# A change to a kernel

A Trainium2 kernel in raw Bass. Each change is traced through the code before it is run; then its result is given, and at the end why.

## The inputs

From the reference program:

~~~python
kernel_name = 'mk_recurrent_d1_jaxref_r8_bffde0'
_drawn_inputs = setup_inputs
def setup_inputs(seed: int=0):
    np.random.seed(seed)
    _w = jnp.asarray
    def _L0_attn_setup():
        import jax, jax.numpy as jnp
        import numpy as np
        from jax.scipy.special import logsumexp
        B, L, E = (2, 128, 128)
        H, D = (8, 64)
        N_ITERS = 20
        key = jax.random.key(seed)
        ks = jax.random.split(key, 5)
        s_in = 1.0 / np.sqrt(E)
        s_out = 1.0 / np.sqrt(H * D)
        return {'x': jax.random.normal(ks[0], (B, L, E), jnp.float32), 'Wq': jax.random.normal(ks[1], (E, H * D), jnp.float32) * s_in, 'bq': jnp.zeros((H * D,), jnp.float32), 'Wk': jax.random.normal(ks[2], (E, H * D), jnp.float32) * s_in, 'bk': jnp.zeros((H * D,), jnp.float32), 'Wv': jax.random.normal(ks[3], (E, H * D), jnp.float32) * s_in, 'bv': jnp.zeros((H * D,), jnp.float32), 'Wo': jax.random.normal(ks[4], (H * D, E), jnp.float32) * s_out, 'bo': jnp.zeros((E,), jnp.float32)}
    _L0_attn_in = _L0_attn_setup()
    def _L0_ffn_setup():
        import jax, jax.numpy as jnp
        import numpy as np
        B, N, D = (4, 256, 128)
        SPARSITY = 0.01
        key = jax.random.key(seed)
        k1, k2, k3 = jax.random.split(key, 3)
        x = jax.random.normal(k1, (B, N, D), dtype=jnp.float32)
        spatial = jax.random.normal(k2, (D, D), dtype=jnp.float32) * 0.02
        freq = jnp.fft.fft(spatial, axis=-1)
        k = int(D * SPARSITY)
        mag = jnp.abs(freq)
        kth = jax.lax.top_k(mag, k)[0][:, -1:]
        w_sparse = jnp.where(mag >= kth, freq, 0.0 + 0j)
        bias = jax.random.normal(k3, (D,), dtype=jnp.float32) * 0.01
        return {'x': x, 'w_freq_real': jnp.real(w_sparse).astype(jnp.float32), 'w_freq_imag': jnp.imag(w_sparse).astype(jnp.float32), 'bias': bias}
    _L0_ffn_in = _L0_ffn_setup()
    _d = {'L0_attn_x': _L0_attn_in['x'], 'L0_attn_Wq': _L0_attn_in['Wq'], 'L0_attn_bq': _L0_attn_in['bq'], 'L0_attn_Wk': _L0_attn_in['Wk'], 'L0_attn_bk': _L0_attn_in['bk'], 'L0_attn_Wv': _L0_attn_in['Wv'], 'L0_attn_bv': _L0_attn_in['bv'], 'L0_attn_Wo': _L0_attn_in['Wo'], 'L0_attn_bo': _L0_attn_in['bo'], 'L0_ffn_w_freq_real': _L0_ffn_in['w_freq_real'], 'L0_ffn_w_freq_imag': _L0_ffn_in['w_freq_imag'], 'L0_ffn_bias': _L0_ffn_in['bias']}
    _x0 = _d['L0_attn_x']
    _d['L0_attn_x'] = jax.random.normal(jax.random.fold_in(jax.random.key(seed), 1), (2, 1024, 128), dtype=_x0.dtype)
    del _x0
    return _d
def setup_inputs(seed=0):
    import zlib
    import numpy as np
    out = dict(_drawn_inputs(seed))
    spreads = {'L0_attn_bq': (0.0, 0.8),
     'L0_attn_bk': (0.0, 0.8),
     'L0_attn_bv': (0.0, 0.342),
     'L0_attn_bo': (0.0, 0.351)}
    factors = {'L0_ffn_bias': 8.0}
    for name, (base, spread) in spreads.items():
        noise = np.random.default_rng([zlib.crc32(name.encode()), seed]).standard_normal(out[name].shape)
        drawn = base * np.exp(spread * noise) if base else spread * noise
        out[name] = jnp.asarray(drawn.astype(out[name].dtype))
    for name, factor in factors.items():
        out[name] = (out[name] * factor).astype(out[name].dtype)
    return out
~~~

## The kernel

This version passes the check below.

~~~python
from contextlib import ExitStack
import math
import concourse.bass as bass
from concourse import mybir
F32 = mybir.dt.float32
F16 = mybir.dt.float16
BF16 = mybir.dt.bfloat16
ACT = mybir.ActivationFunctionType
ALU = mybir.AluOpType
AX = mybir.AxisListType
P = 128
B, L, E = 2, 1024, 128
H, D = 8, 64
NT = L // P
NM = B * H
ITERS = 20
HALF = ITERS // 2
EPS = 1e-5
SCALE = 1.0 / math.sqrt(D)
SHIFT = 14 * math.log(2.0)
G = 4
GW = P // G
HALF_L = L // 2
A_ROW = D
def high_halves(ap):
    return ap.bitcast(BF16)[:, 1::2]
def gated_sinkhorn_attention(nc, a, q_hi, q_lo, k_hi, k_lo, v_dram, o_dram, g_dram, out):
    with ExitStack() as ctx:
        def sb(name, shape, dt=F32):
            return ctx.enter_context(nc.sbuf_tensor(name, shape, dt))
        def sem(name):
            return ctx.enter_context(nc.semaphore(name))
        k_jp = [sb(f"k_jp{s}", [P, NT, 2, L], F16) for s in range(3)]
        k_ip = [sb(f"k_ip{s}", [P, 2, NT, L], F16) for s in range(3)]
        q_main, q_ext = sb("q_main", [P, L], F16), sb("q_ext", [P, L], F16)
        k_main, k_ext = sb("k_main", [P, L], F16), sb("k_ext", [P, L], F16)
        vals = sb("vals", [P, NT * D])
        vals_bf = sb("vals_bf", [P, 3, NT * D], BF16)
        blocks = sb("blocks", [P, 2 * NT * GW])
        vec = {(s, side): sb(f"vec_{side}{s}", [P, NT * 3]) for s in range(3) for side in "uv"}
        ident = sb("ident", [P, P], F16)
        neg_max = sb("neg_max", [P, NT], F16)
        ps_mv = {r: ctx.enter_context(nc.psum_tensor(f"ps_{r}", [P, 512], F32)) for r in "XY"}
        ps_log = [ctx.enter_context(nc.psum_tensor(f"ps_log{i}", [P, 2, 512], F32)) for i in range(2)]
        ps_row = ctx.enter_context(nc.psum_tensor("ps_row", [P, 2, 512], F32))
        init, ident_zero = sem("init"), sem("ident_zero")
        qk_in, v_in, o_out = sem("qk_in"), sem("v_in"), sem("o_out")
        mv_done = {r: sem(f"mv_done_{r}") for r in "XY"}
        chain = {r: sem(f"chain_{r}") for r in "XY"}
        vec_ready = {r: sem(f"vec_ready_{r}") for r in "XY"}
        log_ready, rows_done = sem("log_ready"), sem("rows_done")
        max_ready, neg_ready, bias_ready = sem("max_ready"), sem("neg_ready"), sem("bias_ready")
        row_ps, row_ready = sem("row_ps"), sem("row_ready")
        turned = sem("turned")
        exp_done, lo_done = sem("exp_done"), sem("lo_done")
        v0_exp, v0_step, v0_ready = sem("v0_exp"), sem("v0_step"), sem("v0_ready")
        w_step, w_copied, w_ready = sem("w_step"), sem("w_copied"), sem("w_ready")
        av_mm, av_sum = sem("av_mm"), sem("av_sum")
        o_ready = sem("o_ready")
        x_in, c_in, w_in = [sem(f"x_in{b}") for b in range(B)], sem("c_in"), sem("w_in")
        qk_w_in = sem("qk_w_in")
        const_ready, ln_step, var_ready, std_ready = sem("const_ready"), sem("ln_step"), sem("var_ready"), sem("std_ready")
        w_mm, w_hi, w_out = sem("w_mm"), sem("w_hi"), sem("w_out")
        stored_first, stored, stored_v = sem("stored_first"), sem("stored"), [sem(f"stored_v{b}") for b in range(B)]
        v_mm, v_out, v_sum = sem("v_mm"), sem("v_out"), sem("v_sum")
        sig_done, g_done = sem("sig_done"), sem("g_done")
        e_in, e_ident = sem("e_in"), sem("e_ident")
        e_turned, e_copied = sem("e_turned"), sem("e_copied")
        e_mm, e_read = sem("e_mm"), sem("e_read")
        e_step, e_out, e_written = sem("e_step"), sem("e_out"), sem("e_written")
        block = ctx.enter_context(nc.Block())
        def o_stage(s):
            return k_ip[s][:, 0, 0, :].bitcast(F32)
        def k_stage(s, buf):
            width = P // 2
            at = (NT - 2 + buf) * width
            return k_ip[s][:, :, :, :].rearrange("p h t n -> p (h t) n").bitcast(F32)[:, :, at:at + width]
        def flat(k, dt=F32):
            names = "p t h n -> p (t h n)"
            return k[:, :, :, :].rearrange(names).bitcast(dt) if dt != F16 else k[:, :, :, :].rearrange(names)
        T = B * NT
        taken = [0]
        def piece(n):
            taken[0] += n
            return flat(k_ip[2])[:, taken[0] - n:taken[0]]
        i_x = flat(k_jp[0])[:, 0:T * E].rearrange("p (t e) -> p t e", e=E)
        i_sq = flat(k_jp[0])[:, T * E:2 * T * E].rearrange("p (t e) -> p t e", e=E)
        i_hl = {n: flat(k, F16).rearrange("p (h c t) -> p h c t", h=2, c=H // 2) for n, k in (("q", k_jp[1]), ("k", k_ip[1]))}
        i_v = flat(k_jp[2]).rearrange("p (t n) -> p t n", t=T)
        i_xT = piece(B * L)
        i_w = {"v": piece(H * D)}
        i_b = {"q": piece(H // 2), "k": piece(H // 2), "v": piece(H * D), "gate": piece(E)}
        i_y = piece(T * E).rearrange("p (t e) -> p t e", e=E)
        mean, var, rstd = piece(T), piece(T), piece(T)
        eps = piece(1)
        i_sig = flat(k_ip[2])[:, taken[0]:taken[0] + T * E].rearrange("p (t e) -> p t e", e=E)
        i_w["q"], i_w["k"] = piece(H * D), piece(H * D)
        w_re, w_im, d_cos, d_sin, neg_sin, a_re, a_im, gate_map, i_id = (piece(P) for _ in range(9))
        BANKS = 4
        def qk(pair, b):
            return [("qk", n, pair, 2 * b + c) for n in "qk" for c in range(2)]
        FIRST = [("turn", 0), ("turn", 1)] + qk(0, 0)
        MIDDLE = qk(1, 0) + qk(2, 0)
        LATER = [("turn", 2), ("turn", 3)] + qk(3, 0) + \
                [("fourier", 0), ("fourier", 1), ("fourier", 2)] + [i for pair in range(H // 2) for i in qk(pair, 1)] + \
                [("gate", c) for c in range(T // 4)]
        ITEMS = FIRST + MIDDLE + LATER
        def items_after(n):
            first = len(FIRST) + len(MIDDLE) + n + max(n - NT, 0)
            return range(first, first + (1 if n < NT else 2) if n < 2 * NT else len(ITEMS))
        def item_bank(i):
            return (ps_mv["X"][:, :], ps_row[:, 0, :], ps_mv["Y"][:, :], ps_row[:, 1, :])[i % BANKS]
        N_STORED = 16 * (2 * (B * H - 2) + 1)
        e_o = k_jp[1][:, :, :, :].rearrange("p t h n -> p (t h n)").bitcast(F32).rearrange("p (t n) -> p t n", t=B * NT)
        spare = k_ip[1][:, :, :, :].rearrange("p h t n -> p (h t n)").bitcast(F32)
        e_x, e_g, e_y = (spare[:, i * B * L:(i + 1) * B * L].rearrange("p (t e) -> p t e", e=E) for i in range(3))
        spare = spare[:, 3 * B * L:]
        e_wo, e_bo = spare[:, 0:H // 2 * E].rearrange("p (c e) -> p c e", e=E), spare[:, H // 2 * E:H // 2 * E + E]
        e_oT = spare[:, H // 2 * E + E:H // 2 * E + E + 2 * 512].rearrange("p (b n) -> p b n", b=2)
        e_id = spare[:, H // 2 * E + E + 2 * 512:H // 2 * E + E + 2 * 512 + P]
        UNITS = [[(t, c) for c in range(4)] for t in range(NT)] + [[(t, c) for c in range(3)] for t in range(NT, 2 * NT)] + \
                [[(t + i, 3) for i in range(4)] for t in (NT, NT + 4)]
        GROUP = [u // 4 for u in range(2 * NT)] + [4, 5]
        EARLY = 2 * NT
        def o_view(R):
            if isinstance(R, int) and R - 2 >= STORED:
                h = R - 2 - H
                return e_o[:, NT:2 * NT, h * D:(h + 1) * D]
            return None
        def vec3(s, side):
            return vec[s, side][:, :].rearrange("p (t c) -> p t c", c=3)
        def maxima(s, t):
            return vec3(slot(s + 1), "u")[:, t, 1]
        def vec_bf(s, side):
            return vec[s, side][:, :].bitcast(BF16).rearrange("p (t c two) -> p t c two", c=3, two=2)[:, :, :, 1]
        def slot(m_mod):
            return m_mod % 3
        def count(role, R, it, half):
            first = 2 * HALF * (R - 1) if role == "X" else 2 * HALF * R
            return first + 2 * it + half
        def role_slot(role, s):
            return slot(s + 2) if role == "X" else slot(s)
        def wait(eng, semaphore, value):
            if not isinstance(value, int) or value > 0:
                eng.wait_ge(semaphore, value)
        def rounds(eng, one_round):
            one_round(0, 0, False, True, True, False)
            one_round(1, 1, True, True, True, False)
            with eng.Fori(0, 4) as t:
                for c in range(3):
                    one_round(t * 3 + (2 + c), (2 + c) % 3, True, True, True, True)
            one_round(14, 14 % 3, True, True, True, True)
            one_round(15, 0, True, True, False, True)
            one_round(16, 1, True, False, False, True)
            one_round(17, 2, False, False, False, True)
        @block.tensor
        def _(pe):
            def product(role, R, s, it, half):
                n = count(role, R, it, half)
                ms = role_slot(role, s)
                wait(pe, vec_ready[role], n)
                if isinstance(it, int) and it == 0 and half == 0:
                    if role == "X":
                        pe.wait_ge(vec_ready["Y"], 2 * HALF * R)
                    else:
                        pe.wait_ge(v0_ready, NT * (R + 1))
                        pe.wait_ge(exp_done, 2 * NT * (R + 1))
                        pe.wait_ge(lo_done, NT * (R + 1) - 1)
                if isinstance(it, int) and it == 0 and half == 1 and role == "Y":
                    pe.wait_ge(turned, 16 * NT * (R + 1))
                w = vec_bf(ms, "v" if half == 0 else "u")
                for pair in range(NT // 2):
                    for h in range(2):
                        if isinstance(it, int) and (role, it, half, pair, h) == ("Y", 0, 0, NT // 2 - 1, 1):
                            pe.wait_ge(lo_done, NT * (R + 1))
                        for odd in range(2):
                            t = 2 * pair + odd
                            k = k_jp[ms][:, t, h, :] if half == 0 else k_ip[ms][:, h, t, :]
                            for run in range(2):
                                moving = k.rearrange("p (b c r q) -> p r c b q", c=2, r=2, q=GW)[:, run]
                                if odd:
                                    moving = moving[:, ::-1]
                                g = GW * (2 * odd + run)
                                last = nc.tensor.matmul(ps_mv[role][g:g + 3, :], w[:, t, :], moving,
                                                        start=(pair == 0 and h == 0), stop=(pair == NT // 2 - 1 and h == 1))
                last.then_inc(mv_done[role], 1)
            def row_logits(m, t):
                pe.wait_ge(qk_in, 112 * (m + 1))
                wait(pe, exp_done, 2 * NT * m)
                wait(pe, rows_done, NT * m + t)
                for f in range(2):
                    for buf, q in ((0, q_main[0:D, bass.ts(t, P)]), (1, q_ext[D:P, bass.ts(t + 1, P)])):
                        ins = nc.tensor.matmul(ps_log[buf][:, f, :], q, k_main[buf * D:(buf + 1) * D, f * HALF_L:(f + 1) * HALF_L],
                                               start=True, stop=True)
                        if f == 1:
                            ins.then_inc(log_ready, 1)
            def column_logits(m, t, buf):
                pe.wait_ge(row_ready, m + 1)
                if isinstance(m, int) and m == 1:
                    pe.wait_ge(v_out, 2)
                if not isinstance(t, int) or t >= 2:
                    pe.wait_ge(exp_done, 2 * (NT * m + t - 1))
                for f in range(2):
                    cols = slice(f * HALF_L, (f + 1) * HALF_L)
                    nc.tensor.matmul(ps_log[buf][:, f, :], k_main[:, bass.ts(t, P)], q_main[:, cols], start=True, stop=False)
                    last = nc.tensor.matmul(ps_log[buf][:, f, :], k_ext[0:A_ROW + 1, bass.ts(t, P)], q_ext[0:A_ROW + 1, cols],
                                            start=False, stop=True)
                last.then_inc(log_ready, 1)
            def shifts_as_row(m):
                pe.wait_ge(neg_ready, m + 1)
                for t in range(NT):
                    last = nc.tensor.matmul(ps_row[A_ROW:A_ROW + 1, t // 4, (t % 4) * P:(t % 4 + 1) * P], neg_max[:, t:t + 1],
                                            ident[:, :], start=True, stop=True)
                last.then_inc(row_ps, 1)
            def values(R, s, c):
                if c == 0:
                    pe.wait_ge(w_ready, R - 1)
                if c >= 2:
                    pe.wait_ge(av_sum, 4 * (R - 2) + c - 1)
                k = k_jp[slot(s + 1)]
                for i in range(2):
                    for t in range(NT):
                        for h in range(2):
                            last = nc.tensor.matmul(ps_row[:, c % 2, i * 3 * D:(i + 1) * 3 * D],
                                                    k[:, t, h, (2 * c + i) * P:(2 * c + i + 1) * P],
                                                    vals_bf[:, :, t * D:(t + 1) * D],
                                                    start=(t == 0 and h == 0), stop=(t == NT - 1 and h == 1))
                last.then_inc(av_mm, 1)
            def turn_heads(u):
                if u == 0:
                    pe.wait_ge(e_in, 16 * (STORED + 4))
                    pe.wait_ge(e_ident, 2)
                if u == EARLY:
                    pe.wait_ge(o_ready, NM)
                if u >= 2:
                    pe.wait_ge(e_copied, u - 1)
                for i, (t, c) in enumerate(UNITS[u]):
                    last = nc.tensor.transpose(ps_log[0][:, u % 2, i * P:(i + 1) * P], e_o[:, t, c * P:(c + 1) * P], e_id)
                last.then_inc(e_turned, 1)
            def heads_times_wo(u):
                c_out = GROUP[u]
                pe.wait_ge(e_copied, u + 1)
                if c_out >= 2:
                    pe.wait_ge(e_read, c_out - 1)
                for i, (t, c) in enumerate(UNITS[u]):
                    alone = u >= EARLY
                    last = nc.tensor.matmul(ps_log[1][:, c_out % 2, (t % 4) * P:(t % 4 + 1) * P], e_oT[:, u % 2, i * P:(i + 1) * P],
                                            e_wo[:, c, :], start=(alone or i == 0), stop=(alone or i == len(UNITS[u]) - 1))
                last.then_inc(e_mm, 1)
            def input_item(i):
                bank, item = item_bank(i), ITEMS[i]
                before = {"turn": -1, "gate": ITEMS.index(("fourier", 2)), "qk": ITEMS.index(("turn", item[-1])) if item[0] == "qk" else -1,
                          "fourier": i - 1 if item[1] == 2 else -1}[item[0]]
                if max(before, i - BANKS) >= 0:
                    pe.wait_ge(w_out, max(before, i - BANKS) + 1)
                if item[0] == "turn":
                    pe.wait_ge(ln_step, LN_STEPS * (item[1] + 1))
                    for j in range(4):
                        last = nc.tensor.transpose(bank[:, j * P:(j + 1) * P], i_x[:, 4 * item[1] + j, :], i_id)
                elif item[0] == "qk":
                    _, n, pair, c = item
                    last = nc.tensor.matmul(bank[:, :], i_w[n][:, pair * P:(pair + 1) * P], i_xT[:, c * 512:(c + 1) * 512], start=True, stop=True)
                elif item[0] == "fourier":
                    first, second = ((w_re, d_cos), (w_im, d_sin)), ((w_im, d_cos), (w_re, neg_sin))
                    (l0, r0), (l1, r1) = (first, second, ((a_re, d_cos), (a_im, neg_sin)))[item[1]]
                    nc.tensor.matmul(bank[:, 0:P], l0, r0, start=True, stop=False)
                    last = nc.tensor.matmul(bank[:, 0:P], l1, r1, start=False, stop=True)
                elif item[0] == "gate":
                    for j in range(4):
                        t = 4 * item[1] + j
                        last = nc.tensor.matmul(bank[:, j * P:(j + 1) * P], i_xT[:, t * P:(t + 1) * P], gate_map, start=True, stop=True)
                last.then_inc(w_mm, 1)
            def project_values(t, bank):
                pe.wait_ge(v_out, t + 1)
                nc.tensor.matmul(ps_row[:, bank, :], i_xT[:, bass.ts(t, P)], i_w["v"], start=True, stop=True).then_inc(v_mm, 1)
            pe.wait_ge(const_ready, 3)
            for i in range(len(FIRST)):
                if i == 2:
                    pe.wait_ge(qk_w_in, 16 * 4)
                input_item(i)
            for i in range(len(FIRST), len(FIRST) + len(MIDDLE)):
                input_item(i)
            pe.wait_ge(c_in, 64)
            pe.wait_ge(const_ready, 4)
            pe.wait_ge(w_in, 16 * 3)
            pe.wait_ge(init, INIT)
            for t in range(NT):
                if t % 2 == 0:
                    row_logits(0, t)
                for i in items_after(t):
                    input_item(i)
            shifts_as_row(0)
            for t in range(NT):
                column_logits(0, t, t % 2)
                for i in items_after(NT + t):
                    input_item(i)
            for i in items_after(2 * NT):
                input_item(i)
            pe.wait_ge(w_out, len(ITEMS))
            def one_round(R, s, has_x, has_y, builds, finishes):
                m = R + 1
                def step(it, after=lambda slot_no: None):
                    for half in range(2):
                        if has_y:
                            product("Y", R, s, it, half)
                        after(2 * half)
                        if has_x:
                            product("X", R, s, it, half)
                        after(2 * half + 1)
                rows_at = ROWS_AT if has_x else ROWS_AT_ALONE
                def between(it, n):
                    at = 4 * it + n
                    if finishes and at in VALUES_AT:
                        values(R, s, VALUES_AT.index(at))
                    if builds and at in rows_at:
                        row_logits(m, 2 * rows_at.index(at))
                    if builds and at == SHIFT_AT:
                        shifts_as_row(m)
                for it in range(BUILD_IT):
                    step(it, lambda n: between(it, n))
                if builds:
                    if isinstance(R, int) and R == 0:
                        for t in range(NT):
                            step(BUILD_IT + t, lambda n: project_values(2 * t + n // 2, n // 2) if n % 2 else
                                 column_logits(m, t, t % 2) if n == 0 else None)
                        return
                    with pe.Fori(0, NT // 2) as i:
                        for j in range(2):
                            step(i * 2 + (BUILD_IT + j), lambda n: column_logits(m, i * 2 + j, j) if n == 0 else None)
                elif has_y:
                    with pe.Fori(BUILD_IT, HALF) as it:
                        step(it)
                elif has_x:
                    def output_unit(it, n):
                        if n % 2 == 0:
                            u = 2 * (it - BUILD_IT) + n // 2
                            turn_heads(u)
                            if u:
                                heads_times_wo(u - 1)
                    for it in range(BUILD_IT, HALF):
                        step(it, lambda n: output_unit(it, n))
                    heads_times_wo(EARLY - 1)
            rounds(pe, one_round)
            for u in (EARLY, EARLY + 1):
                turn_heads(u)
            for u in (EARLY, EARLY + 1):
                heads_times_wo(u)
        @block.vector
        def _(dve):
            nc.vector.memset(k_ext[A_ROW:A_ROW + 1, :], 1.0).then_inc(init, 1)
            def factor(role, R, s, it, half):
                n = count(role, R, it, half)
                side = "u" if half == 0 else "v"
                ms = role_slot(role, s)
                v, bf = vec3(ms, side), vec_bf(ms, side)
                tiles = blocks[:, :].rearrange("p (c b r) -> p c b r", c=2, b=NT)
                low, high = slice(0, P // 2), slice(P // 2, P)
                done = CHAIN * n
                dve.wait_ge(mv_done[role], n + 1)
                nc.vector.transpose(blocks[:, :].rearrange("p (b r) -> p b r", r=GW), ps_mv[role][:, :].rearrange("p (b q) -> p b q", q=GW))\
                    .then_inc(chain[role], 1)
                dve.wait_ge(chain[role], done + 1)
                nc.vector.tensor_copy(tiles[low, 0, :, 3:6], tiles[high, 1, :, 0:3]).then_inc(chain[role], 1)
                nc.vector.tensor_copy(tiles[high, 0, :, 3:6], tiles[low, 1, :, 0:3]).then_inc(chain[role], 1)
                dve.wait_ge(chain[role], done + 3)
                nc.vector.reduce_sum(v[:, :, 1], tiles[:, 0, :, 0:6], axis=AX.X).then_inc(chain[role], 1)
                dve.wait_ge(chain[role], done + 4)
                nc.vector.reciprocal(v[:, :, 0], v[:, :, 1]).then_inc(chain[role], 1)
                dve.wait_ge(chain[role], done + 5)
                nc.vector.tensor_tensor(v[:, :, 1], v[:, :, 0], bf[:, :, 0], ALU.subtract).then_inc(chain[role], 1)
                dve.wait_ge(chain[role], done + 6)
                nc.vector.tensor_tensor(v[:, :, 2], v[:, :, 1], bf[:, :, 1], ALU.subtract).then_inc(vec_ready[role], 1)
            def row_max(m, s, t, buf):
                dve.wait_ge(log_ready, 2 * NT * m + t + 1)
                nc.vector.reduce_max(maxima(s, bass.ds(t, 1)), ps_log[buf][:, :, :], axis=AX.XY).then_inc(rows_done, 1)
            def negate_rows(m, s):
                dve.wait_ge(rows_done, NT * m + NT)
                nc.vector.tensor_scalar(neg_max[:, :], maxima(s, slice(None)), -1.0, None, ALU.mult).then_inc(neg_ready, 1)
            def column_max(m, s, t, buf):
                dve.wait_ge(log_ready, 2 * NT * m + NT + t + 1)
                nc.vector.reduce_max(maxima(s, bass.ts(t, 1)), ps_log[buf][:, :, :], axis=AX.XY).then_inc(max_ready, 1)
            def sum_values(R, s, c):
                o = o_stage(slot(s + 1)).rearrange("p (t d) -> p t d", d=D)
                dve.wait_ge(av_mm, 4 * (R - 2) + c + 1)
                nc.vector.reduce_sum(o[:, 2 * c:2 * c + 2, :],
                                     ps_row[:, c % 2, 0:6 * D].rearrange("p (i c d) -> p i d c", i=2, c=3),
                                     axis=AX.X).then_inc(av_sum, 1)
            e_steps = [0]
            def output_group(c):
                tiles = slice(4 * (c if c < 4 else c - 2), 4 * (c if c < 4 else c - 2) + 4)
                y = e_y[:, tiles, :]
                dve.wait_ge(e_mm, 4 * (c + 1) if c < 4 else EARLY + c - 3)
                more = e_bo.unsqueeze(1).broadcast_to([P, 4, E]) if c < 4 else y
                nc.vector.tensor_tensor(y, ps_log[1][:, c % 2, :].rearrange("p (t e) -> p t e", t=4), more, ALU.add).then_inc(e_read, 1)
                if c in (2, 3):
                    return
                dve.wait_ge(e_read, c + 1)
                e_steps[0] += 1
                nc.vector.tensor_tensor(y, y, e_g[:, tiles, :], ALU.mult).then_inc(e_step, 1)
                dve.wait_ge(e_step, e_steps[0])
                nc.vector.tensor_tensor(y, y, e_x[:, tiles, :], ALU.add).then_inc(e_out, 1)
            def one_round(R, s, has_x, has_y, builds, finishes):
                m = R + 1
                def step(it, after=lambda slot_no: None):
                    for half in range(2):
                        if has_y:
                            factor("Y", R, s, it, half)
                        after(2 * half)
                        if has_x:
                            factor("X", R, s, it, half)
                        after(2 * half + 1)
                rows_at = ROWS_AT if has_x else ROWS_AT_ALONE
                def between(it, n):
                    at = 4 * it + n
                    if finishes and at in VALUES_AT:
                        sum_values(R, s, VALUES_AT.index(at))
                    if builds and at in rows_at:
                        for t in (0, 1):
                            row_max(m, s, 2 * rows_at.index(at) + t, t)
                        if at == rows_at[-1]:
                            negate_rows(m, s)
                    if finishes and at == SHIFT_AT - 1:
                        dve.wait_ge(o_ready, R - 1)
                for it in range(BUILD_IT):
                    step(it, lambda n: between(it, n))
                if builds:
                    with dve.Fori(0, NT // 2) as i:
                        for j in range(2):
                            step(i * 2 + (BUILD_IT + j), lambda n: column_max(m, s, i * 2 + j, j) if n == 0 else None)
                elif has_y:
                    with dve.Fori(BUILD_IT, HALF) as it:
                        step(it)
                elif has_x:
                    for it in range(BUILD_IT, HALF):
                        step(it, lambda n: output_group((it - BUILD_IT) // 2 - 1) if n == 0 and it > BUILD_IT and it % 2 == 0 else None)
                    output_group(3)
            def normalise(g):
                part = slice(g * 4, g * 4 + 4)
                x = i_x[:, part, :]
                first = LN_STEPS * g
                dve.wait_ge(x_in[g // 2], 16)
                nc.vector.reduce_sum(mean[:, part], x, axis=AX.X).then_inc(ln_step, 1)
                yield
                dve.wait_ge(ln_step, first + 1)
                nc.vector.tensor_scalar(mean[:, part], mean[:, part], 1.0 / E, None, ALU.mult).then_inc(ln_step, 1)
                dve.wait_ge(ln_step, first + 2)
                nc.vector.tensor_tensor(x, x, mean[:, part].unsqueeze(2).broadcast_to([P, 4, E]), ALU.subtract).then_inc(ln_step, 1)
                yield
                dve.wait_ge(ln_step, first + 3)
                nc.vector.tensor_tensor(i_sq[:, part, :], x, x, ALU.mult).then_inc(ln_step, 1)
                yield
                dve.wait_ge(ln_step, first + 4)
                nc.vector.reduce_sum(var[:, part], i_sq[:, part, :], axis=AX.X).then_inc(var_ready, 1)
                yield
                dve.wait_ge(std_ready, g + 1)
                nc.vector.reciprocal(rstd[:, part], var[:, part]).then_inc(ln_step, 1)
                dve.wait_ge(ln_step, first + 5)
                nc.vector.tensor_tensor(x, x, rstd[:, part].unsqueeze(2).broadcast_to([P, 4, E]), ALU.mult).then_inc(ln_step, 1)
                yield
            def input_item(i):
                bank, item = item_bank(i), ITEMS[i]
                dve.wait_ge(w_mm, i + 1)
                if item[0] == "turn":
                    ins = nc.vector.tensor_copy(i_xT[:, item[1] * 512:(item[1] + 1) * 512], bank[:, :])
                elif item[0] == "qk":
                    _, n, pair, c = item
                    part = i_hl[n][:, :, pair, c * 512:(c + 1) * 512]
                    dve.wait_ge(w_hi, sum(it[0] == "qk" for it in ITEMS[:i + 1]))
                    ins = nc.vector.scalar_tensor_tensor(part[:, 1], bank[:, :], i_b[n][:, pair:pair + 1], part[:, 0], ALU.add, ALU.subtract)
                elif item[0] == "fourier":
                    ins = nc.vector.tensor_scalar((a_re, a_im, gate_map)[item[1]], bank[:, 0:P], (1.0, 1.0, 1.0 / E)[item[1]], None, ALU.mult)
                else:
                    ins = nc.vector.tensor_tensor(i_y[:, 4 * item[1]:4 * item[1] + 4, :], bank[:, :].rearrange("p (t e) -> p t e", t=4),
                                                  i_b["gate"].unsqueeze(1).broadcast_to([P, 4, E]), ALU.add)
                ins.then_inc(w_out, 1)
            for g in range(2):
                for _ in normalise(g):
                    pass
            dve.wait_ge(qk_w_in, 16 * 4)
            for i in range(len(FIRST)):
                input_item(i)
            second = (step for g in (2, 3) for step in normalise(g))
            for i in range(len(FIRST), len(FIRST) + len(MIDDLE)):
                input_item(i)
                for _ in range(2):
                    next(second, None)
            dve.wait_ge(w_in, 16 * 3)
            for t in range(NT):
                row_max(0, 2, t, t % 2)
                for i in items_after(t):
                    input_item(i)
            negate_rows(0, 2)
            for t in range(NT):
                column_max(0, 2, t, t % 2)
                for i in items_after(NT + t):
                    input_item(i)
            for i in items_after(2 * NT):
                input_item(i)
            rounds(dve, one_round)
            output_group(4)
            output_group(5)
        @block.scalar
        def _(act):
            def exponentials(m, s, t, buf):
                k = k_jp[slot(s + 1)]
                logits = ps_log[buf][:, :, :].rearrange("p f n -> p (f n)")
                bias = maxima(s, bass.ds(t, 1))
                act.wait_ge(max_ready, NT * m + t + 1)
                nc.scalar.activation(bias, bias, ACT.Copy, scale=-SCALE, bias=SHIFT).then_inc(bias_ready, 1)
                act.wait_ge(bias_ready, NT * m + t + 1)
                nc.scalar.activation(vec3(slot(s + 1), "v")[:, bass.ds(t, 1), 0], bias, ACT.Exp, scale=-1.0).then_inc(v0_exp, 1)
                wait(act, lo_done, NT * m + t - 1)
                nc.scalar.activation(k[:, bass.ds(t, 1), 0, :], logits.unsqueeze(1), ACT.Exp, bias=bias, scale=SCALE).then_inc(exp_done, 1)
                nc.scalar.activation(k_stage(slot(s + 1), buf), logits.rearrange("p (b n) -> p b n", b=2 * NT), ACT.Exp, bias=bias,
                                     scale=SCALE).then_inc(exp_done, 1)
            def row_to_operand(m):
                act.wait_ge(row_ps, m + 1)
                if isinstance(m, int) and m == 1:
                    nc.scalar.activation(q_ext[A_ROW:A_ROW + 1, 0:HALF_L], ps_row[A_ROW:A_ROW + 1, 0, :], ACT.Copy).then_inc(row_ready, 1)
                    nc.scalar.activation(q_ext[A_ROW:A_ROW + 1, HALF_L:L], ps_row[A_ROW:A_ROW + 1, 1, :], ACT.Copy).then_inc(v_out, 2)
                    return
                nc.scalar.activation(q_ext[A_ROW:A_ROW + 1, :], ps_row[A_ROW:A_ROW + 1, :, :].rearrange("p f n -> p (f n)"), ACT.Copy)\
                    .then_inc(row_ready, 1)
            def copy_unit(u):
                act.wait_ge(e_turned, u + 1)
                if u >= 2:
                    act.wait_ge(e_mm, u - 1)
                width = len(UNITS[u]) * P
                nc.scalar.activation(e_oT[:, u % 2, 0:width], ps_log[0][:, u % 2, 0:width], ACT.Copy).then_inc(e_copied, 1)
            def input_item(i):
                if ITEMS[i][0] == "qk":
                    _, n, pair, c = ITEMS[i]
                    act.wait_ge(w_mm, i + 1)
                    nc.scalar.activation(i_hl[n][:, 0, pair, c * 512:(c + 1) * 512], item_bank(i)[:, :], ACT.Identity,
                                         bias=i_b[n][:, pair:pair + 1]).then_inc(w_hi, 1)
            act.wait_ge(const_ready, 1)
            def deviation(g):
                part = slice(g * 4, g * 4 + 4)
                act.wait_ge(var_ready, g + 1)
                nc.scalar.activation(var[:, part], var[:, part], ACT.Sqrt, bias=eps, scale=1.0 / E).then_inc(std_ready, 1)
            deviation(0)
            deviation(1)
            act.wait_ge(qk_w_in, 16 * 4)
            for i in range(len(FIRST)):
                input_item(i)
            for i in range(len(FIRST), len(FIRST) + len(MIDDLE)):
                input_item(i)
                if i - len(FIRST) in (2, 4):
                    deviation((i - len(FIRST)) // 2 + 1)
            for t in range(NT):
                for i in items_after(t):
                    input_item(i)
            row_to_operand(0)
            for t in range(NT):
                for i in items_after(NT + t):
                    input_item(i)
                exponentials(0, 2, t, t % 2)
            for i in items_after(2 * NT):
                input_item(i)
            act.wait_ge(w_out, len(ITEMS))
            nc.scalar.activation(i_sig, i_y, ACT.Sigmoid).then_inc(sig_done, 1)
            def one_round(R, s, has_x, has_y, builds, finishes):
                m = R + 1
                if finishes:
                    for c in range(2):
                        act.wait_ge(w_step, 2 * (R - 2) + c + 1)
                        nc.scalar.activation(vals_bf[:, c, :], vals[:, :], ACT.Copy).then_inc(w_copied, 1)
                if not builds:
                    if has_x and not has_y:
                        for u in range(EARLY):
                            copy_unit(u)
                    return
                row_to_operand(m)
                if isinstance(R, int) and R == 0:
                    act.wait_ge(stored, N_STORED)
                wait(act, av_mm, 4 * (m - 2) if not isinstance(m, int) or m >= 3 else 0)
                wait(act, o_out, 16 * (m - 2) if not isinstance(m, int) or m >= 3 else 0)
                if isinstance(R, int) and R == 1:
                    for b in range(B):
                        act.wait_ge(stored_v[b], 16 * NT)
                with act.Fori(0, NT // 2) as i:
                    for j in range(2):
                        exponentials(m, s, i * 2 + j, j)
                        if isinstance(R, int) and R == 0:
                            for bank in range(2):
                                t = i * 4 + (2 * j + bank)
                                act.wait_ge(v_mm, t + 1)
                                nc.scalar.activation(i_v[:, bass.ds(t, 1), :], ps_row[:, bank, :].unsqueeze(1), ACT.Copy).then_inc(v_out, 1)
            rounds(act, one_round)
            copy_unit(EARLY)
            copy_unit(EARLY + 1)
        @block.gpsimd
        def _(pool):
            nc.gpsimd.memset(eps, EPS).then_inc(const_ready, 1)
            nc.gpsimd.memset(i_id, 0.0).then_inc(const_ready, 1)
            pool.wait_ge(const_ready, 2)
            nc.gpsimd.affine_select(out=i_id, in_=i_id, compare_op=ALU.not_equal, fill=1.0,
                                    base=0, pattern=[[-1, P]], channel_multiplier=1).then_inc(const_ready, 1)
            pool.wait_ge(c_in, 64)
            nc.gpsimd.tensor_scalar(neg_sin, d_sin, -1.0, None, ALU.mult).then_inc(const_ready, 1)
            nc.gpsimd.memset(ident[:, :], 0.0).then_inc(ident_zero, 1)
            pool.wait_ge(ident_zero, 1)
            nc.gpsimd.affine_select(out=ident[:, :], in_=ident[:, :], compare_op=ALU.not_equal, fill=1.0,
                                    base=0, pattern=[[-1, P]], channel_multiplier=1).then_inc(init, 1)
            def values_and_output(R, ms):
                pool.wait_ge(vec_ready["X"], 2 * HALF * (R - 1))
                pool.wait_ge(v_in, 16 * (R - 1))
                v = vec3(ms, "v")[:, :, 0].unsqueeze(2).broadcast_to([P, NT, D])
                first = vals[:, :].rearrange("p (t d) -> p t d", d=D)
                nc.gpsimd.tensor_tensor(first, first, v, ALU.mult).then_inc(w_step, 1)
                pool.wait_ge(w_copied, 2 * (R - 2) + 1)
                nc.gpsimd.tensor_tensor(vals[:, :], vals[:, :], vals_bf[:, 0, :], ALU.subtract).then_inc(w_step, 1)
                pool.wait_ge(w_copied, 2 * (R - 2) + 2)
                nc.gpsimd.tensor_tensor(vals_bf[:, 2, :], vals[:, :], vals_bf[:, 1, :], ALU.subtract).then_inc(w_ready, 1)
                o = o_stage(ms).rearrange("p (t d) -> p t d", d=D)
                u = vec3(ms, "u")[:, :, 0].unsqueeze(2).broadcast_to([P, NT, D])
                pool.wait_ge(av_sum, 4 * (R - 1))
                kept = o_view(R)
                nc.gpsimd.tensor_tensor(o if kept is None else kept, o, u, ALU.mult).then_inc(o_ready, 1)
            def one_round(R, s, has_x, has_y, builds, finishes):
                if isinstance(R, int) and R == NM:
                    pool.wait_ge(av_mm, 4 * STORED)
                    pool.wait_ge(o_out, 16 * STORED)
                    nc.gpsimd.memset(e_id, 0.0).then_inc(e_ident, 1)
                    pool.wait_ge(e_ident, 1)
                    nc.gpsimd.affine_select(out=e_id, in_=e_id, compare_op=ALU.not_equal, fill=1.0,
                                            base=0, pattern=[[-1, P]], channel_multiplier=1).then_inc(e_ident, 1)
                if finishes:
                    values_and_output(R, slot(s + 1))
                if builds:
                    k = k_jp[slot(s + 1)]
                    with pool.Fori(0, NT // 2) as i:
                        for j in range(2):
                            t = i * 2 + j
                            v, bf = (x[:, bass.ds(t, 1), :] for x in (vec3(slot(s + 1), "v"), vec_bf(slot(s + 1), "v")))
                            pool.wait_ge(v0_exp, NT * (R + 1) + t + 1)
                            nc.gpsimd.tensor_tensor(v[:, :, 1], v[:, :, 0], bf[:, :, 0], ALU.subtract).then_inc(v0_step, 1)
                            pool.wait_ge(v0_step, NT * (R + 1) + t + 1)
                            nc.gpsimd.tensor_tensor(v[:, :, 2], v[:, :, 1], bf[:, :, 1], ALU.subtract).then_inc(v0_ready, 1)
                            pool.wait_ge(exp_done, 2 * NT * (R + 1) + 2 * t + 2)
                            pieces = "p o (b n) -> p (o b) n"
                            nc.gpsimd.tensor_tensor(k[:, bass.ds(t, 1), 1, :].rearrange(pieces, b=2 * NT), k_stage(slot(s + 1), j),
                                                    k[:, bass.ds(t, 1), 0, :].rearrange(pieces, b=2 * NT), ALU.subtract).then_inc(lo_done, 1)
                            if isinstance(R, int) and R == 0:
                                for bank in range(2):
                                    v = i_v[:, bass.ds(i * 4 + (2 * j + bank), 1), :]
                                    pool.wait_ge(v_out, i * 4 + (2 * j + bank + 3))
                                    nc.gpsimd.tensor_tensor(v, v, i_b["v"].unsqueeze(1), ALU.add).then_inc(v_sum, 1)
            one_round(-1, 2, False, False, True, False)
            pool.wait_ge(sig_done, 1)
            nc.gpsimd.tensor_tensor(i_y, i_y, i_sig, ALU.mult).then_inc(g_done, 1)
            rounds(pool, one_round)
        @block.sync
        def _(sp):
            def load_qk(m):
                if m == 0:
                    sp.wait_ge(stored_first, 16 * 4)
                for dst, src in ((q_main[0:D, :], q_hi), (q_main[D:P, :], q_lo), (q_ext[0:D, :], q_hi), (q_ext[D:P, :], q_hi),
                                 (k_main[0:D, :], k_hi), (k_main[D:P, :], k_hi), (k_ext[0:D, :], k_lo)):
                    sp.dma_start(dst, src[m]).then_inc(qk_in, 16)
            def turn_tile(m, ms, t):
                sp.wait_ge(lo_done, NT * m + t + 1)
                sp.dma_start_transpose(k_ip[ms][:, :, :, t * P:(t + 1) * P].rearrange("p h t n -> p (h t) n"),
                                       k_jp[ms][:, t, :, :].rearrange("p h n -> p (h n)")).then_inc(turned, 16)
            tokens = a["L0_attn_x"].rearrange("b (t p) e -> b p t e", p=P)
            def load_tokens(b):
                sp.dma_start(i_x[:, b * NT:(b + 1) * NT, :], tokens[b]).then_inc(x_in[b], 16)
            load_tokens(0)
            for n in "qk":
                sp.dma_start(i_w[n], a[f"L0_attn_W{n}"]).then_inc(qk_w_in, 16)
                sp.dma_start(i_b[n], a[f"L0_attn_b{n}"].rearrange("(c p) -> p c", p=P), allow_slow_non_contiguous=True).then_inc(qk_w_in, 16)
            load_tokens(1)
            for dst, src in ((d_cos, "dft_cos"), (d_sin, "dft_sin"), (w_re, "L0_ffn_w_freq_real"), (w_im, "L0_ffn_w_freq_imag")):
                sp.dma_start(dst, a[src]).then_inc(c_in, 16)
            sp.dma_start(i_w["v"], a["L0_attn_Wv"]).then_inc(w_in, 16)
            for dst, src in ((i_b["v"], a["L0_attn_bv"]), (i_b["gate"], a["L0_ffn_bias"])):
                sp.dma_start(dst, src.rearrange("(a n) -> a n", a=1).partition_broadcast(P)).then_inc(w_in, 16)
            n_stored = [0]
            def store_item(i):
                item = ITEMS[i]
                if item[0] == "qk" and item[3] % 2:
                    _, n, pair, c = item
                    b = c // 2
                    m = b * H + 2 * pair
                    sp.wait_ge(w_out, i + 1)
                    for h, dst in enumerate({"q": (q_hi, q_lo), "k": (k_hi, k_lo)}[n]):
                        sp.dma_start(dst[m:m + 2].rearrange("m d t -> (m d) t"), i_hl[n][:, h, pair, b * L:(b + 1) * L])\
                            .then_inc(stored_first if m == 0 else stored, 16)
                        n_stored[0] += m > 0
            for i in range(len(FIRST)):
                store_item(i)
            load_qk(0)
            for i in range(len(FIRST), len(FIRST) + len(MIDDLE)):
                store_item(i)
            for t in range(NT):
                for i in items_after(t):
                    store_item(i)
            for t in range(NT):
                for i in items_after(NT + t):
                    store_item(i)
                if t == NT - 1:
                    sp.wait_ge(log_ready, 2 * NT)
                    load_qk(1)
                turn_tile(0, 0, t)
            for i in items_after(2 * NT):
                store_item(i)
            assert 16 * (n_stored[0] + 1) == N_STORED
            def one_round(R, s, has_x, has_y, builds, finishes):
                m = R + 1
                if builds and R > 0:
                    sp.wait_ge(log_ready, 2 * NT * m)
                    if R == 1:
                        sp.wait_ge(stored, N_STORED)
                    load_qk(m)
                if R == 0:
                    sp.wait_ge(g_done, 1)
                    sp.dma_start(g_dram, i_y).then_inc(stored, 16)
                if finishes:
                    sp.wait_ge(av_mm, 4 * (R - 1))
                if has_x:
                    if R == 1:
                        for b in range(B):
                            sp.wait_ge(stored_v[b], 16 * NT)
                    sp.dma_start(vals[:, :].unsqueeze(1),
                                 v_dram[bass.ds(R - 1, 1)].rearrange("m p t d -> p m (t d)")).then_inc(v_in, 16)
                if finishes and R - 2 < STORED:
                    sp.wait_ge(o_ready, R - 1)
                    o = o_stage(slot(s + 1))
                    sp.dma_start(o_dram[bass.ds(R - 2, 1)].rearrange("m p t d -> p m (t d)"), o.unsqueeze(1)).then_inc(o_out, 16)
                if R == NM - 1:
                    sp.wait_ge(o_out, 16 * STORED)
                    for i in range(STORED):
                        b, h = i // H, i % H
                        sp.dma_start(e_o[:, b * NT:(b + 1) * NT, h * D:(h + 1) * D], o_dram[i]).then_inc(e_in, 16)
                    sp.dma_start(e_wo, a["L0_attn_Wo"].rearrange("(c p) e -> p c e", p=P)).then_inc(e_in, 16)
                    sp.dma_start(e_bo, a["L0_attn_bo"].rearrange("(a n) -> a n", a=1).partition_broadcast(P)).then_inc(e_in, 16)
                    sp.dma_start(e_x, a["L0_attn_x"].rearrange("b (t p) e -> p (b t) e", p=P)).then_inc(e_in, 16)
                    sp.dma_start(e_g, g_dram).then_inc(e_in, 16)
                if builds:
                    if finishes:
                        sp.wait_ge(o_out, 16 * (R - 1))
                    for t in range(NT):
                        turn_tile(m, slot(s + 1), t)
                        if R == 0:
                            for t_v in (2 * t, 2 * t + 1):
                                b = t_v // NT
                                sp.wait_ge(v_sum, t_v + 1)
                                sp.dma_start(v_dram[b * H:(b + 1) * H, :, t_v % NT, :].rearrange("h p d -> p h d"),
                                             i_v[:, t_v, :].rearrange("p (h d) -> p h d", h=H)).then_inc(stored_v[b], 16)
            for R in range(0, NM + 2):
                one_round(R, R % 3, 1 <= R <= NM, 0 <= R < NM, R + 1 < NM, R >= 2)
            out_tiles = out.rearrange("b (t p) e -> p (b t) e", p=P)
            for c in range(4):
                sp.wait_ge(e_out, c + 1)
                sp.dma_start(out_tiles[:, 4 * c:4 * c + 4, :], e_y[:, 4 * c:4 * c + 4, :]).then_inc(e_written, 16)
            sp.wait_ge(e_written, 16 * 4)
CHAIN = 6
LN_STEPS = 6
VALUES_AT = (2, 3, 4, 5)
ROWS_AT = (2, 3, 4, 5)
ROWS_AT_ALONE = (0, 2, 4, 6)
SHIFT_AT = 7
BUILD_IT = HALF - NT
STORED = NM - 2
INIT = 2
def build(nc, a, out):
    def scratch(name, shape, dt):
        return nc.dram_tensor(name, shape, dt, kind="Internal").ap()
    q_hi, q_lo, k_hi, k_lo = (scratch(n, [NM, D, L], F16) for n in ("q_hi", "q_lo", "k_hi", "k_lo"))
    v_dram = scratch("v_scratch", [NM, P, NT, D], F32)
    o_dram = scratch("o_scratch", [STORED, P, NT, D], F32)
    g_dram = scratch("g_scratch", [P, B * NT, E], F32)
    gated_sinkhorn_attention(nc, a, q_hi, q_lo, k_hi, k_lo, v_dram, o_dram, g_dram, out)
_INS = ["L0_attn_x", "L0_attn_Wq", "L0_attn_bq", "L0_attn_Wk", "L0_attn_bk", "L0_attn_Wv", "L0_attn_bv", "L0_attn_Wo", "L0_attn_bo",
        "L0_ffn_w_freq_real", "L0_ffn_w_freq_imag", "L0_ffn_bias"]
def kernel(**inputs):
    import numpy as _np
    import concourse.bacc as _bacc
    from concourse import mybir as _mybir
    from concourse.bass_utils import run_bass_kernel_spmd as _run
    nc = _bacc.Bacc("TRN2", target_bir_lowering=False, num_devices=1)
    arrays = {name: _np.ascontiguousarray(inputs[name]) for name in _INS}
    turn = 2.0 * _np.pi * (_np.outer(_np.arange(E), _np.arange(E)) % E) / E
    arrays["dft_cos"] = _np.cos(turn).astype(_np.float32)
    arrays["dft_sin"] = _np.sin(turn).astype(_np.float32)
    aps = {name: nc.dram_tensor(f"in_{name}", a.shape, _mybir.dt.from_np(a.dtype), kind="ExternalInput").ap() for name, a in arrays.items()}
    out = nc.dram_tensor("out_0", (B, L, E), _mybir.dt.float32, kind="ExternalOutput").ap()
    build(nc, aps, out)
    r = _run(nc, [{f"in_{name}": a for name, a in arrays.items()}], core_ids=[0])
    return r.results[0]["out_0"]
~~~

## The check

Each version is built for the chip and then run in the instruction-level simulator with its race detector on. The run must end, and the outputs must be finite and agree with the reference within bounds. A version can fail by a data race, a semaphore race, a deadlock, NaN or inf, wrong values, a read of memory that it has not written, or a refusal by the build. The simulator fills memory that was never written with NaN and refuses most reads of bytes that still belong to an earlier tile. The race detector takes semaphore waits and drains, with what follows from them, as order. Queue order serves between TensorE's matmuls and transposes, except in the row-tile case below; on another engine it does not order a compute instruction's write after an earlier compute instruction's read, whatever the distance. It also counts as data races, when nothing orders them, two engines on one PSUM bank and 32-partition quadrant, reads included; two matmuls from different row tiles of one tiling mode into one bank and quadrant; and two Pool instructions in which different Q7 cores both read or both write the same 16 partitions, the cores being counted from each operand's start partition. A wait on an engine's compute instruction covers its earlier compute instructions. Most reads of SBUF or PSUM bytes last written under another tensor's name are refused, padding included.

## Change 1, to the kernel above

~~~diff
--- before.py
+++ after.py
@@ -208,6 +208,8 @@
                 last.then_inc(log_ready, 1)
             def shifts_as_row(m):
                 pe.wait_ge(neg_ready, m + 1)
+                if isinstance(m, int) and m == 2:
+                    pe.wait_ge(v_out, T + 2)
                 for t in range(NT):
                     last = nc.tensor.matmul(ps_row[A_ROW:A_ROW + 1, t // 4, (t % 4) * P:(t % 4 + 1) * P], neg_max[:, t:t + 1],
                                             ident[:, :], start=True, stop=True)
@@ -653,11 +655,13 @@
         @block.sync
         def _(sp):
             def load_qk(m):
-                if m == 0:
-                    sp.wait_ge(stored_first, 16 * 4)
-                for dst, src in ((q_main[0:D, :], q_hi), (q_main[D:P, :], q_lo), (q_ext[0:D, :], q_hi), (q_ext[D:P, :], q_hi),
-                                 (k_main[0:D, :], k_hi), (k_main[D:P, :], k_hi), (k_ext[0:D, :], k_lo)):
-                    sp.dma_start(dst, src[m]).then_inc(qk_in, 16)
+                for n, main, ext in (("q", ((q_main, 0, 0), (q_main, D, 1)), ((q_ext, 0, 0), (q_ext, D, 0))),
+                                     ("k", ((k_main, 0, 0), (k_main, D, 0)), ((k_ext, 0, 1),))):
+                    if m == 0:
+                        sp.wait_ge(w_out, ITEMS.index(("qk", n, 0, 1)) + 1)
+                    for dst, row, h in main + ext:
+                        src = i_hl[n][0:D, h, 0, 0:L] if m == 0 else {"q": (q_hi, q_lo), "k": (k_hi, k_lo)}[n][h][m]
+                        sp.dma_start(dst[row:row + D, :], src).then_inc(qk_in, 16)
             def turn_tile(m, ms, t):
                 sp.wait_ge(lo_done, NT * m + t + 1)
                 sp.dma_start_transpose(k_ip[ms][:, :, :, t * P:(t + 1) * P].rearrange("p h t n -> p (h t) n"),
@@ -687,10 +691,8 @@
                         sp.dma_start(dst[m:m + 2].rearrange("m d t -> (m d) t"), i_hl[n][:, h, pair, b * L:(b + 1) * L])\
                             .then_inc(stored_first if m == 0 else stored, 16)
                         n_stored[0] += m > 0
-            for i in range(len(FIRST)):
-                store_item(i)
             load_qk(0)
-            for i in range(len(FIRST), len(FIRST) + len(MIDDLE)):
+            for i in range(len(FIRST) + len(MIDDLE)):
                 store_item(i)
             for t in range(NT):
                 for i in items_after(t):
@@ -700,6 +702,7 @@
                     store_item(i)
                 if t == NT - 1:
                     sp.wait_ge(log_ready, 2 * NT)
+                    sp.wait_ge(stored_first, 16 * 4)
                     load_qk(1)
                 turn_tile(0, 0, t)
             for i in items_after(2 * NT):
@@ -707,11 +710,6 @@
             assert 16 * (n_stored[0] + 1) == N_STORED
             def one_round(R, s, has_x, has_y, builds, finishes):
                 m = R + 1
-                if builds and R > 0:
-                    sp.wait_ge(log_ready, 2 * NT * m)
-                    if R == 1:
-                        sp.wait_ge(stored, N_STORED)
-                    load_qk(m)
                 if R == 0:
                     sp.wait_ge(g_done, 1)
                     sp.dma_start(g_dram, i_y).then_inc(stored, 16)
@@ -740,6 +738,11 @@
                     if finishes:
                         sp.wait_ge(o_out, 16 * (R - 1))
                     for t in range(NT):
+                        if t == NT - 1 and m + 1 < NM:
+                            sp.wait_ge(log_ready, 2 * NT * (m + 1))
+                            if R == 0:
+                                sp.wait_ge(stored, N_STORED)
+                            load_qk(m + 1)
                         turn_tile(m, slot(s + 1), t)
                         if R == 0:
                             for t_v in (2 * t, 2 * t + 1):
~~~

### Trace

1. Hunks in diff order.
 - `shifts_as_row`: for int m == 2, PE waits `v_out` >= T + 2; touches `ps_row` and `v_out`.
 - `load_qk`: m = 0 now reads `i_hl` (in `k_jp[1]`, `k_ip[1]`) and waits on `w_out` instead of `stored_first`; other m read DRAM.
 - Preamble: `load_qk(0)` moves ahead of every `store_item`; FIRST and MIDDLE stores merge into one loop.
 - Preamble t == 7: adds `stored_first` >= 64 before `load_qk(1)`.
 - Top of SP's `one_round`: the `log_ready`/`stored`/`load_qk(m)` block goes.
 - Turn loop, t == 7: waits `log_ready`, for R == 0 also `stored`, then calls `load_qk(m + 1)`.

2. Contents of `load_qk(0)`. The old pairs were q_main[0:64]=q_hi, q_main[64:128]=q_lo, q_ext both halves q_hi, k_main both halves k_hi, k_ext[0:64]=k_lo. The new tuples give (q_main,0,0), (q_main,64,1), (q_ext,0,0), (q_ext,64,0), (k_main,0,0), (k_main,64,0), (k_ext,0,1): the same seven, so 7 × 16 = 112 on `qk_in`. `i_hl` is p, h=2, c=4, t=2048, which is 16384 fp16 and fills the row. Head 0 of batch 0 is partitions 0:64, pair 0, columns 0:1024, because the store maps `(m d)` from partition 0 and uses `b * L`. Both sides are [64, 1024] fp16 with partitions in dim 0 only, a plain SBUF copy on SP without a cast. The operand is legal.

3. Are those bytes written when read? FIRST is turn0, turn1, q c0, q c1, k c0, k c1. `ITEMS.index(("qk","q",0,1))` is 3, so the wait is `w_out` >= 4; for k it is 6. Only DVE increments `w_out`, once per item in order. The high half comes from ACT, and DVE waits `w_hi` before its `scalar_tensor_tensor`, so value 4 covers both halves of q c0 and c1, and 6 those of k. The writes go under the same tensors, `k_jp[1]` and `k_ip[1]`. Nothing DVE needs there waits on an SP instruction now behind the loads: inputs through `qk_w_in` and `load_tokens(1)` are issued earlier. The read is covered.

4. Who overwrites those sources later? `exponentials(1)` writes `k_jp[1]` and the stage in `k_ip[1]`. Matrix 0's copies end before `qk_in` >= 112, which PE waits before `row_logits(0)`; the chain through `log_ready`, `max_ready` reaches ACT. The four m = 0 DRAM stores are covered by `stored_first` >= 64 on SP, then `load_qk(1)`, `qk_in` >= 224, `row_logits(1)`, DVE, ACT. Other stores are held by ACT's `stored` >= `N_STORED`. Count: 32 stores minus 4, plus `g_dram`, is 29, and 16 × 29 = 464 = 16 × (2 × 14 + 1). No write after read is open.

5. DRAM reads. `load_qk(1)` reads row 1, part of pair 0's m:m+2 store, covered by `stored_first` (two q, two k stores, 64). `load_qk(2)` in R = 0 waits `stored` >= 464, with the `g_dram` store issued earlier in that same SP round. Later loads follow that wait on SP. All reads come after landed stores.

6. Range of the moved load. Formerly R = 1..14 loaded m = 2..15. Now `m + 1 < NM` holds for R = 0..13, loading 2..15. At R = 0 the wait is 32, at R = 6 it is 16 × 8 = 128, at R = 13 it is 240; these equal the old thresholds for the same loaded matrix. Each matrix adds 16 (four row pairs, eight columns), so the threshold means that every column product of matrix m has completed.

7. Overwriting operands earlier: does anything still read or write q/k? Only row and column logits read them. ACT writes `q_ext` row 64 in `row_to_operand`, ordered through `row_ready`, column logits and `log_ready`. For m = 1 the second half signals `v_out` 2, and `column_logits` waits for that. `k_ext` row 64 is outside [0:64]. `qk_in` for m + 1 rises only after PE passed its wait for m. This closes on `log_ready`.

8. Deadlock: can SP at t == 7 of round R block what it awaits? `column_logits(m, 7)` needs `exp_done` through tile 5; exponentials need `lo_done` from Pool, `max_ready`, `av_mm` and `o_out` 16 × (R - 1). That last store is issued earlier in SP's same round. In R = 0, PE's `project_values(13)` needs `v_out` 14, given by ACT alone. PE's `turned` threshold in round R concerns matrix R, turned in the previous SP round. The next product needing matrix m turned comes in the next round, after all column logits. No cycle.

9. What did the late load order implicitly? Formerly `load_qk(2)` came after SP's `v_sum` waits for t_v = 14, 15, so `qk_in` 336 implied ACT's value copies were done. Now it is issued before those two. Does R = 1 touch `ps_row` while ACT reads it? `row_logits(2)` uses `ps_log`, with `exp_done` >= 32. `shifts_as_row(2)` writes `ps_row` banks 0 and 1, where `project_values(14)` and (15) landed. The skill's PSUM page makes a TensorE write against a ScalarE read of one bank and quadrant an error, so this place matters. `v_out` totals 2 + 16 = 18 = T + 2; `rounds` calls R = 1 with an int, so m == 2 takes the branch. The last projections precede it on PE, so 18 is reached. Closed by the new wait.

10. Other round-1 uses of the input scratch. `exponentials(2)` overwrites `i_v` in `k_jp[2]` and stages over `k_ip[2]` (`i_xT`, `i_b`, `i_y`). ACT at R == 1 still waits `stored_v[b]` >= 128 for both batches, which follows all `v_sum` and so Pool's reads; `i_y` is covered by `stored`. `vals` loading at R = 1 waits `stored_v` on SP. `maxima` writes a slot-2 vector column that aliases nothing in the scratch. `neg_max` is rewritten after `log_ready` of matrix 2, past PE's read in `shifts_as_row(1)`.

11. Turn tiles and staging. The stage buffers occupy the columns of tiles 6 and 7; `turn_tile(m, 7)` keeps its `lo_done` wait and only issues after the loads. The `o_stage` overlap keeps `o_out` 16 × (R - 1). Plain copies beside transposes need no order by the DMA page, and all transposes stay on SP.

12. Forecast: no fault is found. The riskiest new access is PE's `shifts_as_row(2)` into `ps_row` against ACT's last value copies, closed by `pe.wait_ge(v_out, T + 2)`; next is the SBUF read in `load_qk(0)`, closed by `w_out` >= 4 and >= 6. A pass is expected.

Verdict before the run: it passes the check (chance of passing: 90 in 100).

### Result

The version passed the check.

## Why change 1 passed

A near version failed with a data race:

~~~text
PsumBankConflict: PSUM bank conflict (core 0): PE WRITE(ps_row) and the earlier Activation READ(ps_row) both use PSUM bank 6, partitions 64-95, and nothing orders them: the earlier instruction is Activation instruction #119 and engine PE is only synchronized with Activation instructions through #118.
Prior Instruction I-10093 : ACT Activation out=[dt.float32@k_jp2_set:R[Activation_tmp_10091][[8192, 128], [1, 512]]] in=[dt.float32@ps_row_set:[[1024, 128], [1, 512]], 0, 1, 0] func=ActivationFunctionType.Copy  update:S[v_out]++1
[cut]
~~~

From that version to this one:

~~~diff
--- before.py
+++ after.py
@@ -209,4 +209,6 @@
             def shifts_as_row(m):
                 pe.wait_ge(neg_ready, m + 1)
+                if isinstance(m, int) and m == 2:
+                    pe.wait_ge(v_out, T + 2)
                 for t in range(NT):
                     last = nc.tensor.matmul(ps_row[A_ROW:A_ROW + 1, t // 4, (t % 4) * P:(t % 4 + 1) * P], neg_max[:, t:t + 1],
~~~

The place most likely to break is `shifts_as_row(2)` writing `ps_row` while ACT still copies value projections out of it.

Before the change, SP issued `load_qk(2)` after `sp.wait_ge(v_sum, t_v + 1)` for t_v = 15. Pool raises that count only after `v_out` reaches 18, so PE's `qk_in` wait of 336 implied that every ACT copy had finished. Now the load is issued at t = 7, before the waits for t_v = 14 and 15. What remains reaches only `v_out` 16, which covers copies 0 to 13. `exp_done` 32 does not help, because ACT issues copies 14 and 15 after those exponentials.

The two versions differ only in `pe.wait_ge(v_out, T + 2)`, that is 2 + 16 = 18. Without it the run reported PE's write against an ACT `Copy` of `ps_row` into `k_jp2`, with `S[v_out]++1`, in bank 6, partitions 64-95. `A_ROW` = 64 lies in that quadrant. The PE instruction is cut from the message; given the diff it is very likely `shifts_as_row(2)`, against copy 14 (bank 0 of `ps_row`).

The deciding rule, stated by the message and by the Trainium skill's PSUM page, is that two engines on one bank and quadrant need an order, reads included.

On a chip. No chip run of this version is shown, and a pass in the simulator leaves that open.

The trace in hindsight. Step 9 decided it: it found that the earlier load lost the order that the `v_sum` waits gave, placed projections 14 and 15 in the two banks of `ps_row`, and counted `v_out` to 18. The near version's message shows the same hazard once the wait is gone. The recounts agree: 464 for `N_STORED`, 32, 128 and 240 for the moved `log_ready` waits, and 4 and 6 for `w_out`. The pass also bears out, in the simulator, the deadlock argument of step 8 and the `w_out` cover of step 3.

To carry over. When a DMA load is moved ahead of other waits on its queue, list what its completion semaphore used to imply for engines that never waited on those events directly, and check each PSUM bank that they go on to write.
